# A change to a kernel

A Trainium2 kernel in Tile. Each change is traced through the code before it is run; then its result is given, and at the end why.

## The inputs

From the reference program:

~~~python
kernel_name = 'mk_xattn_seq_d1_seqx_r4_95ed9b'
~~~

The reference program's inputs, by name, type and shape:

~~~text
x: float32 [4, 512, 512]
ctx_2048: float32 [4, 512, 512]
mask_BxS2_bf1: bool [4, 512]
L0_xattn_ln1_w: float32 [512]
L0_xattn_ln1_b: float32 [512]
L0_xattn_q_w: float32 [512, 512]
L0_xattn_q_b: float32 [512]
L0_xattn_k_w: float32 [512, 512]
L0_xattn_k_b: float32 [512]
L0_xattn_v_w: float32 [512, 512]
L0_xattn_v_b: float32 [512]
L0_xattn_cproj_w: float32 [512, 512]
L0_xattn_cproj_b: float32 [512]
L0_xattn_ln2_w: float32 [512]
L0_xattn_ln2_b: float32 [512]
L0_xattn_fc_w: float32 [512, 2048]
L0_xattn_fc_b: float32 [2048]
L0_xattn_proj_w: float32 [2048, 512]
L0_xattn_proj_b: float32 [512]
~~~

## The kernel

This version passes the check below.

~~~python
from contextlib import ExitStack
import numpy as np
import concourse.bass as bass
import concourse.tile as tile
from concourse import mybir
from concourse.bass import ts
from concourse.masks import make_identity
from concourse._compat import with_exitstack
F32 = mybir.dt.float32
U8 = mybir.dt.uint8
AF = mybir.ActivationFunctionType
ALU = mybir.AluOpType
PSUM = bass.MemoryType.PSUM
FMAX = float(np.finfo(np.float32).max)
EPS = 1e-5
P = 128
B, L, D, H = 4, 512, 512, 16
HD = D // H
INNER = 4 * D
NT = L // P
ND = D // P
NG = ND
HG = H // NG
NF = INNER // P
NQ = 4
FQ = NF // NQ
NI = P // HD
NW = B * NG
AHEAD = 3
LAG = 4
WARM = 16
LN1W, LN1B, QB, KB, LN2W, LN2B, FCB = 0, 4, 8, 12, 16, 20, 24
NVEC = 24 + NF
@with_exitstack
def xattn_block(ctx: ExitStack, tc: tile.TileContext, x, encT, mask, q_w, k_w, v_w, c_w, fc_w, p_w, vecs, rows, out):
    nc = tc.nc
    scale = float(np.float32(1.0) / np.sqrt(HD).astype(np.float32))
    const = ctx.enter_context(tc.tile_pool(name="const", bufs=1))
    one = ctx.enter_context(tc.tile_pool(name="one", bufs=1))
    two = ctx.enter_context(tc.tile_pool(name="two", bufs=2))
    kqp = ctx.enter_context(tc.tile_pool(name="kqp", bufs=4))
    five = ctx.enter_context(tc.tile_pool(name="five", bufs=5))
    six = ctx.enter_context(tc.tile_pool(name="six", bufs=6))
    tiles = ctx.enter_context(tc.tile_pool(name="tiles", bufs=4))
    small = ctx.enter_context(tc.tile_pool(name="small", bufs=4))
    ps_sc = ctx.enter_context(tc.tile_pool(name="ps_sc", bufs=1, space=PSUM))
    ps_acc = ctx.enter_context(tc.tile_pool(name="ps_acc", bufs=4, space=PSUM))
    ctx.enter_context(tc.manual_schedule())
    ident = const.tile([P, P], F32, tag="ident", name="ident")
    vec = const.tile([P, NVEC], F32, tag="vec", name="vec")
    row = const.tile([P, 3, D], F32, tag="row", name="row")
    m8 = const.tile([P, B, L], U8, tag="m8", name="m8")
    nhalf = const.tile([P, NT], F32, tag="nhalf", name="nhalf")
    wc = const.tile([P, ND, D], F32, tag="wc", name="wc")
    S = {}
    def acc_tile(name):
        return ps_acc.tile([P, D], F32, tag="acc", name=name)
    def ln_stat(key, t, src):
        if t == 0:
            S["mv", key] = small.tile([P, NT, 2], F32, tag="mv", name=f"mv{key[0]}_{key[1]}")
        st = small.tile([P, 6], F32, tag="st", name=f"st{key[0]}_{key[1]}_{t}")
        nc.vector.bn_stats(st, src)
        nc.vector.bn_aggr(S["mv", key][:, t, :], st)
    def ln_rs(key):
        ve = small.tile([P, NT], F32, tag="ve", name=f"ve{key[0]}_{key[1]}")
        nc.gpsimd.tensor_scalar(ve, S["mv", key][:, :, 1], EPS, 1.0, ALU.add, ALU.mult)
        rs = small.tile([P, NT], F32, tag="rs", name=f"rs{key[0]}_{key[1]}")
        nc.gpsimd.tensor_tensor(rs, ve, nhalf, ALU.pow)
        S["rs", key] = rs
    def ln_norm(key, t, dst, src):
        nc.vector.tensor_scalar(
            dst, src, S["mv", key][:, t, 0:1], S["rs", key][:, t : t + 1], ALU.subtract, ALU.mult
        )
    def ln_turn(key, d, xn, dst):
        w, bi = (LN1W, LN1B) if key[0] == 1 else (LN2W, LN2B)
        tp = acc_tile(f"tp{key[0]}_{key[1]}_{d}")
        for t in range(NT):
            nc.tensor.transpose(tp[:, ts(t, P)], xn[t][:, ts(d, P)], ident)
        wd, bd = vec[:, w + d : w + d + 1], vec[:, bi + d : bi + d + 1]
        if d % 2:
            nc.vector.tensor_scalar(dst[:, d, :], tp, wd, bd, ALU.mult, ALU.add)
        else:
            nc.scalar.activation(dst[:, d, :], tp, AF.Identity, bias=bd, scale=wd)
    def queue(b):
        return nc.gpsimd if b else nc.sync
    def load_enc(b):
        S["eT", b] = one.tile([P, ND, L], F32, tag="encT", name=f"encT_{b}")
        for d in range(ND):
            queue(b).dma_start(out=S["eT", b][:, d, :], in_=encT[b, ts(d, P), :])
    def load_x(b):
        S["xn", b] = [tiles.tile([P, D], F32, tag="xn", name=f"xn1_{b}_{t}") for t in range(NT)]
        for t in range(NT):
            queue(b).dma_start(out=S["xn", b][t], in_=x[b, ts(t, P), :])
    def ln1(b):
        xn = S["xn", b]
        for t in range(NT):
            ln_stat((1, b), t, xn[t])
        ln_rs((1, b))
        for t in range(NT):
            ln_norm((1, b), t, xn[t], xn[t])
    def ln1_turn(b, d):
        if d == 0:
            S["xT", b] = one.tile([P, ND, L], F32, tag="xT", name=f"xT_{b}")
        ln_turn((1, b), d, S["xn", b], S["xT", b])
    def make_mb(b):
        mb = one.tile([P, L], F32, tag="mb", name=f"mb_{b}")
        nc.vector.tensor_scalar(mb, m8[:, b, :], 0.0, FMAX, ALU.is_equal, ALU.mult)
        S["mb", b] = mb
    def load_w(w):
        g = w % NG
        for n, src in (("wk", k_w), ("wq", q_w), ("wv", v_w)):
            S[n, w] = two.tile([P, ND, P], F32, tag=n, name=f"{n}_{w}")
            nc.gpsimd.dma_start(out=S[n, w], in_=src[:, g, :, :])
    def prep_k(w):
        b, g = divmod(w, NG)
        kT = kqp.tile([P, L], F32, tag="kT", name=f"kT_{w}")
        acc = acc_tile(f"acck_{w}")
        for d in range(ND):
            nc.tensor.matmul(acc, S["wk", w][:, d, :], S["eT", b][:, d, :], start=(d == 0), stop=(d == ND - 1))
        nc.scalar.activation(kT, acc, AF.Identity, bias=vec[:, KB + g : KB + g + 1], scale=1.0)
        S["kT", w] = kT
    def prep_q(w):
        b, g = divmod(w, NG)
        qT = kqp.tile([P, L], F32, tag="qT", name=f"qT_{w}")
        acc = acc_tile(f"accq_{w}")
        for d in range(ND):
            nc.tensor.matmul(acc, S["wq", w][:, d, :], S["xT", b][:, d, :], start=(d == 0), stop=(d == ND - 1))
        nc.vector.tensor_scalar(qT, acc, vec[:, QB + g : QB + g + 1], -scale, ALU.add, ALU.mult)
        S["qT", w] = qT
    def prep_v(w):
        b, g = divmod(w, NG)
        v = five.tile([P, NT, P], F32, tag="v", name=f"v_{w}")
        acc = acc_tile(f"accv_{w}")
        for t in range(NT):
            for d in range(ND):
                nc.tensor.matmul(
                    acc[:, ts(t, P)], S["eT", b][:, d, ts(t, P)], S["wv", w][:, d, :],
                    start=(d == 0), stop=(d == ND - 1),
                )
        bias = row[:, 0, ts(g, P)]
        nc.vector.tensor_tensor(
            v, acc.rearrange("p (t f) -> p t f", t=NT), bias[:, None, :].broadcast_to([P, NT, P]), ALU.add
        )
        S["v", w] = v
    def scores(w, qt):
        if qt == 0:
            S["sums", w] = small.tile([P, NT, HG], F32, tag="sums", name=f"sums_{w}")
        qT, kT, sums = S["qT", w], S["kT", w], S["sums", w]
        sc = ps_sc.tile([P, HG, L], F32, tag="sc", name=f"sc_{w}_{qt}")
        for h in range(HG):
            r = slice(h * HD, (h + 1) * HD)
            nc.tensor.matmul(sc[:, h, :], qT[r, ts(qt, P)], kT[r, :], start=True, stop=True)
        ps = []
        for h in range(HG):
            s = six.tile([P, L], F32, tag="s", name=f"s_{w}_{qt}_{h}")
            mn = small.tile([P, 1], F32, tag="mn", name=f"mn_{w}_{qt}_{h}")
            nc.vector.tensor_tensor_reduce(
                out=s, in0=sc[:, h, :], in1=S["mb", w // NG], scale=1.0, scalar=FMAX,
                op0=ALU.add, op1=ALU.min, accum_out=mn,
            )
            nc.scalar.activation(s, s, AF.Exp, bias=mn, scale=-1.0, accum_out=sums[:, qt, h : h + 1])
            ps.append(s)
        S["ps", w, qt] = ps
    def turn(w, qt):
        half, q = divmod(qt, 2)
        if q == 0:
            S["tb", w, half] = two.tile([P, NI, 2, NT, HG, HD], F32, tag="tb", name=f"tb_{w}_{half}")
        tb = S["tb", w, half]
        for h in range(HG):
            nc.vector.transpose(tb[:, :, q, :, h, :].rearrange("p j t q -> p t j q"), S["ps", w, qt][h])
        if q == 0:
            return
        pT = one.tile([P, NI, 2, NT, HG, HD], F32, tag="pT", name=f"pT_{w}_{half}")
        for d in range(NI):
            for i in (0, 2, 1, 3):
                j = (i + d) % NI
                nc.sync.dma_start(out=pT[ts(j, HD), i], in_=tb[ts(i, HD), j])
        S["pT", w, half] = pT
    def over_sums(w, half):
        rs = small.tile([P, 2 * HG], F32, tag="rsum", name=f"rsum_{w}_{half}")
        nc.vector.reciprocal(rs, S["sums", w][:, 2 * half : 2 * half + 2, :].rearrange("p t h -> p (t h)"))
        rr = two.tile([P, 2 * HG, HD], F32, tag="rr", name=f"rr_{w}_{half}")
        nc.vector.tensor_copy(rr, rs[:, :, None].broadcast_to([P, 2 * HG, HD]))
        S["rr", w, half] = rr.rearrange("p a d -> p (a d)")
    def turn_sums(w, half):
        tp = acc_tile(f"tpr_{w}_{half}")
        for q in range(2):
            nc.tensor.transpose(tp[:, ts(q, P)], S["rr", w, half][:, ts(q, P)], ident)
        rb = two.tile([P, 2 * P], F32, tag="rb", name=f"rb_{w}_{half}")
        nc.scalar.copy(rb, tp[:, : 2 * P])
        S["rb", w, half] = rb
    def attend(w, half):
        b, g = divmod(w, NG)
        if g == 0 and half == 0:
            S["oT", b] = one.tile([P, NG, L], F32, tag="oT", name=f"oT_{b}")
        v, pT = S["v", w], S["pT", w, half]
        av = acc_tile(f"av_{w}_{half}")
        for t in range(NT):
            for h in range(HG):
                nc.tensor.matmul(
                    av[ts(h, HD), : 2 * P].rearrange("p (a i q) -> p a i q", a=2, i=NI),
                    v[:, t, ts(h, HD)],
                    pT[:, :, :, t, h, :].rearrange("p i a q -> p a i q"),
                    start=(t == 0), stop=(t == NT - 1),
                )
        nc.vector.tensor_tensor(
            S["oT", b][:, g, ts(half, 2 * P)], av[:, : 2 * P], S["rb", w, half], ALU.mult
        )
    def load_hid(b, ts_):
        for t in ts_:
            S["hid", b, t] = six.tile([P, D], F32, tag="hid", name=f"hid_{b}_{t}")
            nc.gpsimd.dma_start(out=S["hid", b, t], in_=x[b, ts(t, P), :])
        for t in ts_:
            nc.gpsimd.tensor_tensor(S["hid", b, t], S["hid", b, t], row[:, 1, :], ALU.add)
    def cproj(b, t):
        acc = acc_tile(f"accc_{b}_{t}")
        for g in range(NG):
            nc.tensor.matmul(acc, S["oT", b][:, g, ts(t, P)], wc[:, g, :], start=(g == 0), stop=(g == NG - 1))
        h = S["hid", b, t]
        nc.vector.tensor_tensor(h, acc, h, ALU.add)
        ln_stat((2, b), t, h)
    def ln2(b):
        ln_rs((2, b))
        S["yn", b] = [tiles.tile([P, D], F32, tag="xn", name=f"xn2_{b}_{t}") for t in range(NT)]
        for t in range(NT):
            h = S["hid", b, t]
            ln_norm((2, b), t, S["yn", b][t], h)
            nc.gpsimd.tensor_tensor(h, h, row[:, 2, :], ALU.add)
    def ln2_turn(b, d):
        if d == 0:
            S["yT", b] = one.tile([P, ND, L], F32, tag="yT", name=f"yT_{b}")
        ln_turn((2, b), d, S["yn", b], S["yT", b])
    def load_fc(b, f):
        S["fw", b, f] = tiles.tile([P, ND, P], F32, tag="fw", name=f"fw_{b}_{f}")
        nc.gpsimd.dma_start(out=S["fw", b, f], in_=fc_w[:, f, :, :])
    def load_p(b, f):
        S["pw", b, f] = tiles.tile([P, D], F32, tag="pw", name=f"pw_{b}_{f}")
        nc.gpsimd.dma_start(out=S["pw", b, f], in_=p_w[ts(f, P), :])
    def fc(b, f):
        q, k = divmod(f, FQ)
        if f == 0:
            for e in range(FQ - 1):
                load_fc(b, e)
        if f + FQ - 1 < NF:
            load_fc(b, f + FQ - 1)
        if k == 0:
            S["gT", b, q] = two.tile([P, FQ, L], F32, tag="gT", name=f"gT_{b}_{q}")
        acc = acc_tile(f"accf_{b}_{f}")
        for d in range(ND):
            nc.tensor.matmul(acc, S["fw", b, f][:, d, :], S["yT", b][:, d, :], start=(d == 0), stop=(d == ND - 1))
        nc.scalar.activation(
            S["gT", b, q][:, k, :], acc, AF.Gelu_apprx_tanh, bias=vec[:, FCB + f : FCB + f + 1], scale=1.0
        )
        if q == 0:
            load_p(b, f)
    def proj(b, q, t):
        acc = acc_tile(f"accp_{b}_{q}_{t}")
        for k in range(FQ):
            nc.tensor.matmul(
                acc, S["gT", b, q][:, k, ts(t, P)], S["pw", b, q * FQ + k], start=(k == 0), stop=(k == FQ - 1)
            )
        h = S["hid", b, t]
        nc.vector.tensor_tensor(h, acc, h, ALU.add)
        if q == NQ - 1:
            nc.sync.dma_start(out=out[b, ts(t, P), :], in_=h)
        elif t == NT - 1:
            for k in range(FQ):
                load_p(b, (q + 1) * FQ + k)
    CHAIN, TURN = 3.4, 0.5
    def do(fn):
        return [(0.0, fn)]
    def A(w):
        if w >= NW:
            return []
        return do(lambda: load_w(w + 1) if w + 1 < NW else None) + [
            (CHAIN, lambda: prep_k(w)),
            (CHAIN, lambda: prep_q(w)),
            (CHAIN, lambda: prep_v(w)),
        ]
    def C(b):
        return [(CHAIN, lambda t=t: cproj(b, t)) for t in range(NT)]
    def turns1(b):
        return [(TURN, lambda d=d: ln1_turn(b, d)) for d in range(ND)]
    def turns2(b):
        return [(TURN, lambda d=d: ln2_turn(b, d)) for d in range(ND)]
    def FC(b, q):
        return [(CHAIN, lambda f=f: fc(b, f)) for f in range(q * FQ, (q + 1) * FQ)]
    def PJ(b, q):
        return [(CHAIN, lambda t=t: proj(b, q, t)) for t in range(NT)]
    def inputs(b):
        return do(lambda: load_x(b)), do(lambda: load_enc(b)) + do(lambda: ln1(b))
    def run(work, budget=None):
        spent = 0.0
        while work and (budget is None or spent + work[0][0] / 2 <= budget):
            cost, fn = work.pop(0)
            fn()
            spent += cost
        return spent
    load_x(0)
    nc.scalar.dma_start(out=vec, in_=vecs)
    make_identity(nc, ident)
    nc.gpsimd.memset(nhalf, -0.5)
    load_enc(0)
    load_w(0)
    warm = acc_tile("warm")
    for _ in range(WARM):
        nc.tensor.matmul(warm[:, :P], ident, ident, start=True, stop=True)
    nc.sync.dma_start(out=m8, in_=mask[None, :, :].broadcast_to([P, B, L]))
    nc.sync.dma_start(out=row, in_=rows[None, :, :].broadcast_to([P, 3, D]))
    ln1(0)
    make_mb(0)
    load_w(1)
    prep_k(0)
    run(turns1(0))
    prep_q(0)
    first = [[] for _ in range(NW)]
    later = [[] for _ in range(NW)]
    first[0] = [(CHAIN, lambda: prep_v(0))] + A(1) + A(2)
    x1, x2 = inputs(1)
    first[1] = x1 + A(3) + x2 + turns1(1)
    later[1] = A(4)
    first[2] = A(5)
    first[3] = A(6)
    for b in range(1, B):
        w = b * NG
        p = b - 1
        lo, hi = (do(lambda p=p, r=r: load_hid(p, r)) for r in ((0, 1), (2, 3)))
        a3 = A(w + AHEAD)
        p3 = PJ(b - 2, 3) if b > 1 else []
        x1, x2 = inputs(b + 1) if b + 1 < B else ([], [])
        x3 = turns1(b + 1) if b + 1 < B else []
        first[w] = x1 + lo + a3[:-1] + p3 + hi + a3[-1:] + x2 + x3
        later[w] = C(p)
        a3 = A(w + 1 + AHEAD)
        first[w + 1] = do(lambda p=p: ln2(p)) + a3 + turns2(p) + FC(p, 0) + FC(p, 1)
        first[w + 2] = A(w + 2 + AHEAD) + PJ(p, 0) + FC(p, 2)
        f3 = FC(p, 3)
        first[w + 3] = A(w + 3 + AHEAD) + PJ(p, 1) + f3[:2]
        if b + 1 < B:
            first[w + 3] += PJ(p, 2) + f3[2:]
    nc.gpsimd.dma_start(out=wc, in_=c_w)
    for w in range(NW):
        if w and w % NG == 0:
            make_mb(w // NG)
        work, rest = first[w], later[w]
        share = sum(c for c, _ in work + rest) / NT
        due = 0.0
        for qt in range(NT):
            u = w * NT + qt
            ready = u >= LAG and u % 2 == 0
            at = divmod((u - LAG) // 2, 2)
            if ready:
                turn_sums(*at)
            scores(w, qt)
            if ready:
                attend(*at)
            if qt == 2:
                work, rest = work + rest, []
            due += share / 2
            due -= run(work, due)
            turn(w, qt)
            if u % 2 == 1:
                over_sums(w, qt // 2)
            due += share / 2
            due -= run(work, due)
        run(work + rest)
    b = B - 1
    p2, p3 = PJ(b - 1, 2), PJ(b - 1, 3)
    run(p2[:1])
    turn_sums(NW - 1, 0)
    attend(NW - 1, 0)
    run(p2[1:] + f3[2:])
    turn_sums(NW - 1, 1)
    attend(NW - 1, 1)
    load_hid(b, (0, 1))
    run(p3[:2])
    load_hid(b, (2, 3))
    run(C(b))
    ln2(b)
    run(p3[2:])
    run(turns2(b))
    f3 = FC(b, 3)
    run(FC(b, 0) + FC(b, 1) + PJ(b, 0) + FC(b, 2) + PJ(b, 1) + f3[:2] + PJ(b, 2) + f3[2:] + PJ(b, 3))
def kernel(**inputs):
    import concourse.bacc as bacc
    from concourse.bass_utils import run_bass_kernel_spmd
    a = {k.replace("L0_xattn_", ""): np.ascontiguousarray(v) for k, v in inputs.items()}
    def chunks(v):
        return v.reshape(-1, P).T
    def by_partition(w):
        return np.ascontiguousarray(w.reshape(-1, P, w.shape[1]).transpose(1, 0, 2))
    def by_chunk(w):
        return np.ascontiguousarray(w.reshape(-1, P, w.shape[1] // P, P).transpose(1, 2, 0, 3))
    arrays = {
        "x": a["x"],
        "encT": np.ascontiguousarray(a["ctx_2048"].transpose(0, 2, 1)),
        "mask": a["mask_BxS2_bf1"].view(np.uint8),
        "q_w": by_chunk(a["q_w"]),
        "k_w": by_chunk(a["k_w"]),
        "v_w": by_chunk(a["v_w"]),
        "c_w": by_partition(a["cproj_w"]),
        "fc_w": by_chunk(a["fc_w"]),
        "p_w": a["proj_w"],
        "vecs": np.ascontiguousarray(
            np.concatenate([chunks(a[n]) for n in ("ln1_w", "ln1_b", "q_b", "k_b", "ln2_w", "ln2_b", "fc_b")], axis=1)
        ),
        "rows": np.stack([a["v_b"], a["cproj_b"], a["proj_b"]]),
    }
    arrays = {f"{n}_dram": v for n, v in arrays.items()}
    nc = bacc.Bacc("TRN2", target_bir_lowering=False, num_devices=1)
    args = [
        nc.dram_tensor(n, v.shape, mybir.dt.from_np(v.dtype), kind="ExternalInput").ap() for n, v in arrays.items()
    ]
    args.append(nc.dram_tensor("out_dram", (B, L, D), F32, kind="ExternalOutput").ap())
    with tile.TileContext(nc) as tc:
        xattn_block(tc, *args)
    r = run_bass_kernel_spmd(nc, [arrays], core_ids=[0])
    return r.results[0]["out_dram"]
~~~

## The check

Each version is built for the chip and then run in the instruction-level simulator with its race detector on. The run must end, and the outputs must be finite and agree with the reference within bounds. A version can fail by a data race, a semaphore race, a deadlock, NaN or inf, wrong values, a read of memory that it has not written, or a refusal by the build. The simulator fills memory that was never written with NaN and refuses most reads of bytes that still belong to an earlier tile. Tile gives a tile its slot at its first write; tiles of one tag take their slots in the order in which the code first writes them, while other ready work may be reordered; a deadlock over slots is found when the kernel is built.

## Change 1, to the kernel above

~~~diff
--- before.py
+++ after.py
@@ -28,7 +28,8 @@
 NW = B * NG
 AHEAD = 3
 LAG = 4
-WARM = 16
+ON_PE = (0, 3, 6)
+WARM = 32
 LN1W, LN1B, QB, KB, LN2W, LN2B, FCB = 0, 4, 8, 12, 16, 20, 24
 NVEC = 24 + NF
 @with_exitstack
@@ -106,11 +107,12 @@
         mb = one.tile([P, L], F32, tag="mb", name=f"mb_{b}")
         nc.vector.tensor_scalar(mb, m8[:, b, :], 0.0, FMAX, ALU.is_equal, ALU.mult)
         S["mb", b] = mb
-    def load_w(w):
+    def load_w(w, queue=nc.gpsimd, names=("wk", "wq", "wv")):
         g = w % NG
         for n, src in (("wk", k_w), ("wq", q_w), ("wv", v_w)):
-            S[n, w] = two.tile([P, ND, P], F32, tag=n, name=f"{n}_{w}")
-            nc.gpsimd.dma_start(out=S[n, w], in_=src[:, g, :, :])
+            if n in names:
+                S[n, w] = two.tile([P, ND, P], F32, tag=n, name=f"{n}_{w}")
+                queue.dma_start(out=S[n, w], in_=src[:, g, :, :])
     def prep_k(w):
         b, g = divmod(w, NG)
         kT = kqp.tile([P, L], F32, tag="kT", name=f"kT_{w}")
@@ -163,6 +165,19 @@
         S["ps", w, qt] = ps
     def turn(w, qt):
         half, q = divmod(qt, 2)
+        if 2 * w + half in ON_PE:
+            if q == 0:
+                S["pT", w, half] = two.tile([P, 2, NT, HG, P], F32, tag="tb", name=f"pT_{w}_{half}")
+            for h in range(HG):
+                tp = acc_tile(f"tpp_{w}_{qt}_{h}")
+                for t in range(NT):
+                    nc.tensor.transpose(tp[:, ts(t, P)], S["ps", w, qt][h][:, ts(t, P)], ident)
+                o = S["pT", w, half][:, q, :, h, :]
+                if h % 2:
+                    nc.vector.tensor_copy(o, tp.rearrange("p (t q) -> p t q", t=NT))
+                else:
+                    nc.scalar.copy(o, tp.rearrange("p (t q) -> p t q", t=NT))
+            return
         if q == 0:
             S["tb", w, half] = two.tile([P, NI, 2, NT, HG, HD], F32, tag="tb", name=f"tb_{w}_{half}")
         tb = S["tb", w, half]
@@ -197,12 +212,13 @@
         av = acc_tile(f"av_{w}_{half}")
         for t in range(NT):
             for h in range(HG):
-                nc.tensor.matmul(
-                    av[ts(h, HD), : 2 * P].rearrange("p (a i q) -> p a i q", a=2, i=NI),
-                    v[:, t, ts(h, HD)],
-                    pT[:, :, :, t, h, :].rearrange("p i a q -> p a i q"),
-                    start=(t == 0), stop=(t == NT - 1),
-                )
+                o = av[ts(h, HD), : 2 * P]
+                if 2 * w + half in ON_PE:
+                    o, p = o.rearrange("p (a q) -> p a q", a=2), pT[:, :, t, h, :]
+                else:
+                    o = o.rearrange("p (a i q) -> p a i q", a=2, i=NI)
+                    p = pT[:, :, :, t, h, :].rearrange("p i a q -> p a i q")
+                nc.tensor.matmul(o, v[:, t, ts(h, HD)], p, start=(t == 0), stop=(t == NT - 1))
         nc.vector.tensor_tensor(
             S["oT", b][:, g, ts(half, 2 * P)], av[:, : 2 * P], S["rb", w, half], ALU.mult
         )
@@ -220,6 +236,8 @@
         nc.vector.tensor_tensor(h, acc, h, ALU.add)
         ln_stat((2, b), t, h)
     def ln2(b):
+        for f in range(FQ - 1):
+            load_fc(b, f)
         ln_rs((2, b))
         S["yn", b] = [tiles.tile([P, D], F32, tag="xn", name=f"xn2_{b}_{t}") for t in range(NT)]
         for t in range(NT):
@@ -238,9 +256,6 @@
         nc.gpsimd.dma_start(out=S["pw", b, f], in_=p_w[ts(f, P), :])
     def fc(b, f):
         q, k = divmod(f, FQ)
-        if f == 0:
-            for e in range(FQ - 1):
-                load_fc(b, e)
         if f + FQ - 1 < NF:
             load_fc(b, f + FQ - 1)
         if k == 0:
@@ -288,7 +303,7 @@
     def PJ(b, q):
         return [(CHAIN, lambda t=t: proj(b, q, t)) for t in range(NT)]
     def inputs(b):
-        return do(lambda: load_x(b)), do(lambda: load_enc(b)) + do(lambda: ln1(b))
+        return do(lambda: load_x(b)), do(lambda: ln1(b)), do(lambda: load_enc(b)) + turns1(b)
     def run(work, budget=None):
         spent = 0.0
         while work and (budget is None or spent + work[0][0] / 2 <= budget):
@@ -300,8 +315,9 @@
     nc.scalar.dma_start(out=vec, in_=vecs)
     make_identity(nc, ident)
     nc.gpsimd.memset(nhalf, -0.5)
+    load_w(0, nc.sync, ("wk",))
     load_enc(0)
-    load_w(0)
+    load_w(0, nc.sync, ("wq", "wv"))
     warm = acc_tile("warm")
     for _ in range(WARM):
         nc.tensor.matmul(warm[:, :P], ident, ident, start=True, stop=True)
@@ -315,24 +331,28 @@
     prep_q(0)
     first = [[] for _ in range(NW)]
     later = [[] for _ in range(NW)]
-    first[0] = [(CHAIN, lambda: prep_v(0))] + A(1) + A(2)
-    x1, x2 = inputs(1)
-    first[1] = x1 + A(3) + x2 + turns1(1)
+    x1, x2, x3 = inputs(1)
+    first[0] = [(CHAIN, lambda: prep_v(0))] + A(1) + x1 + A(2)
+    first[1] = x2 + A(3) + x3
     later[1] = A(4)
     first[2] = A(5)
     first[3] = A(6)
     for b in range(1, B):
         w = b * NG
         p = b - 1
+        x1, x2, x3 = inputs(b + 1) if b + 1 < B else ([], [], [])
         lo, hi = (do(lambda p=p, r=r: load_hid(p, r)) for r in ((0, 1), (2, 3)))
         a3 = A(w + AHEAD)
         p3 = PJ(b - 2, 3) if b > 1 else []
-        x1, x2 = inputs(b + 1) if b + 1 < B else ([], [])
-        x3 = turns1(b + 1) if b + 1 < B else []
-        first[w] = x1 + lo + a3[:-1] + p3 + hi + a3[-1:] + x2 + x3
+        first[w - 1] += x1
+        if b + 1 < B:
+            first[w] = x2 + lo + a3[:-1] + p3 + hi + a3[-1:] + x3
+            p3 = []
+        else:
+            first[w] = lo + a3[:-1] + p3[:2] + hi + a3[-1:]
+            p3 = p3[2:]
         later[w] = C(p)
-        a3 = A(w + 1 + AHEAD)
-        first[w + 1] = do(lambda p=p: ln2(p)) + a3 + turns2(p) + FC(p, 0) + FC(p, 1)
+        first[w + 1] = do(lambda p=p: ln2(p)) + A(w + 1 + AHEAD) + p3 + turns2(p) + FC(p, 0) + FC(p, 1)
         first[w + 2] = A(w + 2 + AHEAD) + PJ(p, 0) + FC(p, 2)
         f3 = FC(p, 3)
         first[w + 3] = A(w + 3 + AHEAD) + PJ(p, 1) + f3[:2]
~~~

### Trace

1. Hunks in order.
 - Constants: `ON_PE = (0, 3, 6)`, `WARM = 32`.
 - `load_w`: gains a queue and a name filter; tags wk, wq, wv.
 - `turn`: a TensorE path that writes `pT` into tag "tb" of pool `two`, through acc banks.
 - `attend`: two views of `pT`.
 - `ln2`/`fc`: the first three `load_fc` calls move from `fc` to `ln2` (tag fw, 4 slots).
 - `inputs`: returns three lists; ln1 comes apart from load_enc.
 - Startup: load_w(0) splits over the sync queue.
 - Work lists: load_x moves one w earlier, and for the last b half of PJ(b-2,3) moves to `first[w+1]`.

2. `load_w(w, queue=nc.gpsimd, ...)`. The parameter `queue` shadows the function `queue(b)` only inside `load_w`; `load_enc` and `load_x` still call the function. `nc` is bound before the def, so the default evaluates. Startup calls `load_w(0, nc.sync, ("wk",))` and then `("wq", "wv")`, so `S["wk",0]`, `S["wq",0]` and `S["wv",0]` are all set before prep_k(0), prep_q(0) and prep_v(0). Each tag is first written as 0, 1, 2, ..., with load_w(2) inside A(1), after prep_v(0). Plain HWDGE loads from sync are legal.

3. `WARM`: 32 matmuls into one bank, each start and stop, never read. The tile is released after the last. Nothing else changes.

4. Shape and space of the new tile: 2*4*4*128 = 4096 fp32 = 16 KiB per partition. The old tb is 4*2*4*4*32 = 4096 fp32. The tag's maximum does not grow.

5. Does the TensorE path give the same matrix? `nc.tensor.transpose(tp[:, ts(t, P)], S["ps", w, qt][h][:, ts(t, P)], ident)` puts key-in-tile on partitions and the 128 queries on columns. It is stored at `[:, q, :, h, :]`, a [P, 4, 128] view matching `tp.rearrange("p (t q) -> p t q")`. `attend` reads `pT[:, :, t, h, :]`, [P, 2, 128], into columns a*128+q. The DMA path has key t*128+j*32+a and query i*32+q, put in order a, i, q. Both give column half-query order, and `rb` keeps that order with partition h*32+d. The values agree.

6. Operand legality: the fp32 transpose writes fp32 PSUM, four 128-column pieces in one 2 KiB bank. The Trainium skill states that a first_mm clears bits rather than data, so four non-accumulating transposes in one bank keep their values. ScalarE and VectorE read PSUM and write SBUF; GpSimd is not involved. Moving operand 256 columns, output 32 partitions at 0/32/64/96 as before. Exponentials are at most 1, with masked ones going to 0.

7. Are all bytes written before `attend`? At q=0, h=0..3 and t=0..3 fill half the tile; q=1 fills the rest; `attend` comes at u = 2n+4, after turn at u = 2n+1. Yes.

8. Can two slots of tag "tb" lock up, since the TensorE pT lives until attend? Number halves n.
 - n=0 is written at u=0,1 and read by attend at u=4.
 - n=1 is written at u=2,3 and freed by its DMAs; no earlier holder of tag "pT" exists.
 - n=2 is first written in turn at u=4, which is called after `attend(*at)` of half 0. Slot free.
 - n=3 (TensorE) at u=6 takes the slot, n=0's or n=1's, that n=2 left; n=1's is freed by its DMAs.
 - n=4 at u=8 needs n=2's DMAs; those wait for the single `pT` slot, freed by attend(1) at u=6.
 - n=5 at u=10 follows attend(3) at u=10.
 - n=6 at u=12 needs n=4's DMAs, whose pT slot was freed by attend(2) at u=8.
 - n=7 at u=14 needs n=5's DMAs, after attend(4) at u=12.
 - n=8 at u=16 follows attend(6) at u=16.
 Each wait points to work that does not depend on the waiter. No cycle.

9. Acc banks: each `turn` on the PE takes four acc tiles, each freed by one copy (scalar for h 0 and 2, vector for h 1 and 3). No other acc tile is held open across `turn`; `av` and `tpr` are evacuated in their own calls. For their data, these transposes wait on exps queued earlier on ScalarE. The six `s` slots are freed by the transposes before the next scores need them. Copies and transposes of different heads use distinct tiles, hence distinct banks while both are live.

10. `ln2` preloads. For each p, `load_fc(b, 0..2)` runs before FC(p,0), so `S["fw", b, 0..2]` exist. fc at f=0 loads 3, the fourth slot; f=1 loads 4 into fw 0's slot, whose matmuls were emitted. Is FC(p-1,3) complete when ln2(p) loads? p=1: f3 of 0 ends in first[7], ln2 in first[9]. p=2: ends in first[11], ln2 in first[13]. p=3: the tail runs `p2[1:] + f3[2:]` before `ln2(b)`. Yes.

11. x moves. load_x(1) in first[0]: xn slots freed by turns1(0), emitted earlier. ln1(1) heads first[1]. load_enc(1) and xT(1) follow A(3), the last reader of encT_0 and xT_0; A(4) in later[1] follows them. load_x(2) in first[3] follows turns1(1). first[4] has ln1(2) first, then prep 7, then load_enc(2) and turns1(2); yn_0 takes xn slots in first[5], after. load_x(3) is appended to first[7], after turns2(0) in first[5]; `first[w - 1] += x1` extends an already assigned list that no later line overwrites. All ordered.

12. The last b (w=12): lo + prep_k + prep_q + proj(1,3,0..1) + hi + prep_v. hid slots: hid_1 has 4 and lo 2, six in all; two projs free two for hi. The later proj(1,3,2..3) stand in first[13], before FC(2,0) and FC(2,1). gT_2_0 takes gT_1_2's slot, read in first[11]; gT_2_1 takes gT_1_3's, read before it. load_p(2,0) needs pw_1_12, also read before. The tail's load_hid(3,(0,1)) takes slots freed by projs 2 and 3.

13. Could sync block there? share = 30.6/4 = 7.65, so proj(1,3,1) falls after turn(u=49). Its output DMA queues behind half 24's pT DMAs, which wait for attend(23) at u=50; hi's second load then holds gpsimd. attend(23) needs v_11, pT_23 and rb, none from gpsimd work queued after hi, and cproj joins only after attend, at `if qt == 2`. It clears.

14. Weighing: no fault was met. The riskiest access is the TensorE pT in the two "tb" slots, closed by `attend(*at)` standing before `turn(w, qt)` in the same trip, with LAG 4 equal to two halves. The remaining doubt is an unseen rule of the builder. The forecast is a pass.

Verdict before the run: it passes the check (chance of passing: 92 in 100).

### Result

The version passed the check. It also gave the right result on a Trainium2 chip.

## Why change 1 passed

A near version deadlocked:

~~~text
DeadlockException: Deadlock detected!
Tile pT_1_1_739 (needed by I-745, InstTensorCopy from kernel.py::179) is waiting for a slot of tag 'pT' of pool 'one' (bufs=1); all of that tag's slots are held by pT_1_0_612.
Tile wq_6_886 (needed by I-887, InstDMACopy from kernel.py::115) is waiting for a slot of tag 'wq' of pool 'two' (bufs=2); all of that tag's slots are held by wq_4_564, wq_5_728.
Tile accq_4_786 (needed by I-787, InstMatmult from kernel.py::129) is waiting for a slot of tag 'acc' of pool 'ps_acc' (bufs=4); all of that tag's slots are held by tpp_1_2_0_740, tpp_1_2_1_746, tpp_1_2_2_752, tpp_1_2_3_758.
[cut]
~~~

From that version to this one:

~~~diff
--- before.py
+++ after.py
@@ -168,5 +168,5 @@
         if 2 * w + half in ON_PE:
             if q == 0:
-                S["pT", w, half] = one.tile([P, 2, NT, HG, P], F32, tag="pT", name=f"pT_{w}_{half}")
+                S["pT", w, half] = two.tile([P, 2, NT, HG, P], F32, tag="tb", name=f"pT_{w}_{half}")
             for h in range(HG):
                 tp = acc_tile(f"tpp_{w}_{qt}_{h}")
~~~

The easiest place to break was the slot of the TensorE-transposed half. In code order `turn(1, 2)` runs at u=6, while `attend(1, 0)`, last reader of `pT_1_0`, runs at u=8.

The near version put the new tile in tag "pT" of pool `one`, with one slot. Its message says `pT_1_1_739`, needed by I-745, waits for the slot held by `pT_1_0_612`. The four `tpp_1_2` tiles, each emptied by a copy into `pT_1_1`, hold all four acc slots, so `accq_4_786` waits. The av tile of `attend(1, 0)` comes later in tag "acc", so the release of `pT_1_0` cannot arrive; the message is cut before av, so this last link is likely. `wq_6_886` waits for slots of `wq_4_564` and `wq_5_728`; prep_q(4), reader of the first, is stuck.

The passing line uses `two.tile(..., tag="tb", ...)`. Half 3 then needs only a free "tb" slot: half 0's is freed by `attend(0, 0)` at u=4 and half 1's by its DMAs into an unheld pT, without any later attend, and half 2 took only one of the two. The deciding rules come from the stated check and message: a slot is taken at first write, in code order within a tag.

The trace in hindsight. The forecast was right. Step 8 decided it: it followed each half through the two "tb" slots, with half 3 at u=6 taking the slot that half 2 left, and "no earlier holder of tag "pT" exists" holds because half 0 lives in "tb". Step 9 named the acc tiles the near version jammed, each freed here by one copy. Recounted: 4096 fp32 or 16 KiB per partition, share 30.6/4 = 7.65, attend(23) at u=50. The pass settles step 14's "unseen rule of the builder" for this build, and the separate chip result settles the chip; step 8 lists halves 0 to 8 only, and later halves were left to the same pattern.

To carry over. When a tile moves to a new writer, check its tag's slots: if the holder's last reader comes later in code order and needs a slot of a tag the waiting work already fills, here acc PSUM tiles, the build deadlocks.
